# A change to a kernel

A Trainium2 kernel in raw Bass. Each change is traced through the code before it is run; then its result is given, and at the end why.

## The inputs

From the reference program:

~~~python
kernel_name = 'mk_prb_d1_jaxref_r4_e0f608'
~~~

The reference program's inputs, by name, type and shape:

~~~text
L0_attn_x: float32 [2, 2048, 512]
L0_attn_qkv_w: float32 [1536, 512]
L0_attn_qkv_norm_w: float32 [512]
L0_attn_proj_w: float32 [512, 512]
L0_attn_proj_norm_w: float32 [512]
L0_attn_norm_w: float32 [512]
L0_attn_s: float32 [16]
L0_ffn_w_gate: float32 [512, 8]
L0_ffn_w_gate_up: float32 [8, 512, 512]
L0_ffn_w_down: float32 [8, 256, 512]
L0_ffn_w_sh_gate_up: float32 [512, 2048]
L0_ffn_w_sh_down: float32 [1024, 512]
~~~

## The kernel

This version passes the check below. Parts that the changes do not touch are left out, as marked.

~~~python
from contextlib import ExitStack
import concourse.bass as bass
from concourse import mybir
ALU = mybir.AluOpType
ACT = mybir.ActivationFunctionType
AX = mybir.AxisListType
F32 = mybir.dt.float32
F16 = mybir.dt.float16
I32 = mybir.dt.int32
P = 128
DIM = 512
HEADS = 16
# ... lines 13 to 26 left out
EXPERTS = 8
TOPK = 2
FFN = 256
# ... lines 30 to 34 left out
TOKENS = 4096
SLOT_TILES = (TOKENS * TOPK // P + EXPERTS - 1 + 1) // 2 * 2
AHEAD = 4
class Ring:
    BANKS = 3
# ... lines 40 to 44 left out
    def at(cls, name, step):
# ... lines 46 to 50 left out
        q, par, last = step
        i = (cls.LAST if last else cls.STEP).index(name)
        bank = i % cls.BANKS
        here = (cls.LAST if last else cls.STEP)[:i]
# ... lines 55 to 57 left out
    def before(cls, name, step):
# ... lines 59 to 67 left out
        first = isinstance(step[0], int) and step[0] == 0 and step[1] == 0
        names = cls.FRONT if first else cls.STEP
        held = latest(names, len(names) - cls.BANKS + 1 + i % cls.BANKS)
        return held, 0 if held in cls.FRONT else -1
def build(nc, x, qkv_w, qkv_nw, proj_w, proj_nw, norm_w, s, w_gate, w_gu, w_dn, w_sgu, w_sdn, out):
    B, N, C = x.shape
    NCH = N // P
    QKV = qkv_w.shape[0]
    E = w_gate.shape[1]
    QT = QKV // P
    x_steps = x.rearrange("b (n p) c -> n p b c", p=P)
    x1_dram = nc.dram_tensor("x1_dram", [B * N, C], F32, kind="Internal").ap()
# ... lines 80 to 86 stand in the diff
    sgu = w_sgu.rearrange("(k p) (h g c) -> g h p k c", p=P, h=2, c=FFN)
    sdn = w_sdn.rearrange("(g f p) c -> g p f c", p=P, f=FT)
    setup_ctx = ExitStack()
    with ExitStack() as kept:
        def sb(ctx, name, shape, dt=F32):
            return ctx.enter_context(nc.sbuf_tensor(name, shape, dt))
        setup_sems = []
        def sem(ctx, name):
            s_ = ctx.enter_context(nc.semaphore(name))
            if ctx is setup_ctx:
                setup_sems.append(s_)
            return s_
        ident = sb(kept, "ident", [P, P])
        ones = sb(kept, "ones", [P, P])
        logits = sb(kept, "logits", [P, B, NCH, E])
        wmax = sb(kept, "wmax", [P, 4, NCH])
# ... lines 103 to 137 left out
        with setup_ctx as c:
# ... lines 139 to 200 left out
            def _(act):
                with nc.allow_non_contiguous_dma(reason="small vectors laid out as columns"):
                    act.dma_start(s_b[:], s.rearrange("(a h) -> a h", a=1).to_broadcast([P, HEADS])).then_inc(in_small, 16)
# ... lines 204 to 207 left out
                    for dst, src in ((qnw_b, qkv_nw), (nw_b, norm_w), (pnw_b, proj_nw)):
                        act.dma_start(dst[:], src.rearrange("(a h) -> a h", a=1).to_broadcast([P, DIM])).then_inc(in_small, 16)
# ... lines 210 to 230 left out
            def _(pool):
# ... lines 232 to 241 left out
                pool.affine_select(out=minus16[:], in_=minus16[:], compare_op=ALU.not_equal, fill=-1.0, base=0,
                                   pattern=[[-1, P]], channel_multiplier=1).then_inc(ident_ready, 1)
# ... lines 244 to 254 left out
            def _(v):
                steps = [0]
                def link(ins):
                    steps[0] += 1
                    ins.then_inc(dve, 1)
                    v.wait_ge(dve, steps[0])
# ... lines 261 to 288 left out
                v.tensor_reduce(gmax[:], wg[:], AX.XY, ALU.max, apply_absolute_value=True).then_inc(gmax_ready, 1)
# ... lines 290 to 315 left out
            def _(pe):
                pe.wait_ge(ident_ready, 1)
                pe.wait_ge(sums_ready, WPARTS)
                pe.matmul(tot[:], ones[:], asum[:], start=True, stop=True).then_inc(tot_ready, 1)
# ... lines 320 to 341 left out
def attention(nc, ctx, sb, sem, k):
# ... lines 343 to 346 left out
    x_steps, x1_steps, xn_steps, NCH, B = k["x_steps"], k["x1_steps"], k["xn_steps"], k["NCH"], k["B"]
    wmax, xT_dram = k["wmax"], k["xT_dram"]
# ... lines 349 to 355 left out
    with ExitStack() as c:
# ... lines 357 to 406 left out
        full = [sem(c, f"ring_full{i}") for i in range(Ring.BANKS)]
# ... lines 408 to 418 left out
        S = {n: sem(c, n) for n in names.split()}
# ... lines 420 to 434 left out
        READ = {"xnT": "xnT_ready", "rt": "logits_ready", "q": "q_ready", "k": "k_ready", "v": "v_ready",
                "kTr": "kS_ready", "kv": "kvm_ready", "ot": "oT_ready", "onT": "yl_ready", "proj": "x1_ready"}
# ... lines 437 to 447 left out
        def filled(eng, name, st):
            b, n = Ring.at(name, st)
            eng.wait_ge(full[b], n + 1)
            return ring[b]
        @block.sync
        def _(sp):
# ... lines 454 to 466 left out
            def load_weights(q, par):
                n = 2 * q + par
                for w, size, a in zip(flat, PART, START):
                    sp.dma_start(wraw[:, par, a:a + size], w[:, bass.ds(n * size, size)]).then_inc(wraw_in[par], 16)
# ... lines 471 to 502 left out
            for par in range(2):
                sp.wait_ge(xn_out[par], 16 * (NCH // 2))
                sp.wait_ge(x1_out[par], 16 * NCH)
                sp.wait_ge(xT_out[par], 16 * (NCH // 2))
# ... lines 507 to 778 left out
        def _(v):
# ... lines 780 to 782 left out
            def norm_stats(q, par):
# ... lines 784 to 790 left out
                v.tensor_scalar(ve[:, par], var, LN_EPS, None, ALU.add).then_inc(S["ve_ready"], 1)
# ... lines 792 to 796 left out
                v.tensor_scalar(hv2[:, par], hv[:, par], F32_EPS, None, ALU.add).then_inc(S["hv2_ready"], 1)
            def norm(q, par):
# ... lines 799 to 803 left out
                for u in range(B):
                    v.tensor_scalar(xn[:, par, u], xl[:, par, u], mv[:, par, u, 0:1], rstd[:, par, u:u + 1],
                                    ALU.subtract, ALU.mult).then_inc(S["xn_ready"], 1)
# ... lines 807 to 840 left out
            def weight_scales():
# ... lines 842 to 846 left out
                v.wait_ge(S["wmax_ready"], NCH)
                v.tensor_reduce(wtop[:], wmax[:], AX.X, ALU.max).then_inc(S["top_ready"], 1)
# ... lines 849 to 877 left out
            def masked_kv(u, q, par, st):
# ... lines 879 to 881 left out
                v.tensor_tensor(kvm[:, u], bank[:].rearrange("p (g e) -> p g e", g=KT),
                                bmask[:, None, :].to_broadcast([P, KT, P]), ALU.mult).then_inc(S["kvm_ready"], 1)
# ... lines 884 to 901 left out
            def second_norm(u, q, par):
# ... lines 903 to 906 left out
                v.tensor_scalar(z2[:, c1], ss2[:, c1], 1.0 / DIM, F32_EPS, ALU.mult, ALU.add).then_inc(S["z2_ready"], 1)
# ... lines 908 to 917 left out
            def residual(u, q, par, st):
# ... lines 919 to 924 left out
                v.scalar_tensor_tensor(out=x1[:, u], in0=bank[:], scalar=g2[:, c1], in1=xr[:, u],
                                       op0=ALU.mult, op1=ALU.add).then_inc(S["x1_ready"], 1)
# ... lines 927 to 982 left out
        def _(pool):
# ... lines 984 to 988 left out
            def decayed_q(q, par):
                n = 2 * q + par
                pool.wait_ge(S["q_ready"], 2 * n + 2)
                pool.tensor_tensor(qlam[:, par].rearrange("p g (u t) -> p g u t", u=B),
                                   qT[:, par].rearrange("p g (u t) -> p g u t", u=B),
                                   lamq[:, :, None, :].to_broadcast([P, KT, B, P]), ALU.mult
                                   ).then_inc(S["qlam_ready"], 1)
            def update(u, q, par):
                n = 2 * q + par
                pool.wait_ge(S["kvm_ready"], 2 * n + u + 1)
                pool.tensor_tensor(state[:, u], state[:, u], lamT[:, :, None].to_broadcast([P, KT, P]), ALU.mult
                                   ).then_inc(S["decayed"], 1)
                pool.wait_ge(S["decayed"], 2 * n + u + 1)
                pool.tensor_tensor(state[:, u], state[:, u], kvm[:, u], ALU.add).then_inc(state_ready[u], 1)
# ... lines 1003 to 1017 left out
                update(1, q, par)
            run_steps(pool, prologue, step)
            pool.wait_ge(S["top_ready"], 1)
# ... lines 1021 to 1028 stand in the diff
    TT = B * NCH
    UNITS = SLOT_TILES + AHEAD
    raw, raw_in = k["raw"], k["raw_in"]
    wscale, gate_inv, up_inv, out_inv = k["wscale"], k["gate_inv"], k["up_inv"], k["out_inv"]
# ... lines 1033 to 1035 left out
    with ExitStack() as c:
        WG = sb(c, "WG", [P, GROUPS + EXPERTS, KT, 2, 2 * FFN], F16)
        WD = sb(c, "WD", [P, GROUPS + EXPERTS, FT, 2, DIM], F16)
        posi = sb(c, "posi", [P, TOPK, TT], I32)
        slots = sb(c, "slots", [P, UNITS, 2], I32)
        unit_e = sb(c, "unit_e", [P, UNITS], I32)
# ... lines 1042 to 1044 left out
        idx = sb(c, "idx", [P, 2, 1], I32)
        xg = sb(c, "xg", [P, 2, DIM])
        idx_ready = sem(c, "idx_ready")
        xg_in = [sem(c, f"xg_in{i}") for i in range(2)]
        def index(v, q, par):
            r = 2 * q + par
            v.tensor_copy(idx[:, par], slots[:, bass.ds(r, 1), 0]).then_inc(idx_ready, 1)
        def gather(pool, q, par, passed):
            r = 2 * q + par
            wait_apart(pool, idx_ready, r + 1, passed)
            pool.indirect_dma_start(out=xg[:, par], out_offset=None, in_=xn_dram,
                                    in_offset=bass.IndirectOffsetOnAxis(ap=idx[:, par, 0:1], axis=0)
                                    ).then_inc(xg_in[par], 16)
        def at_step(a, n):
            return a[n] if isinstance(n, int) else a[bass.ds(n, 1)][0]
        def load_tokens(sp, half, par, n):
            sp.dma_start(xT[:, par], at_step(xT_dram, n)).then_inc(x_ins[half][par], 16)
            sp.dma_start(x1[:, par], at_step(x1_steps, n)).then_inc(x_ins[half][par], 16)
        def gate_up(pe, gu, x, w, tokens):
            for h in range(2):
                for f in range(FT):
                    a0 = h * FFN + f * P
                    for kk in range(KT):
                        for a, b in PASSES:
                            ins = pe.matmul(gu[:, h, f * tokens:(f + 1) * tokens],
                                            w[:, kk, b, a0:a0 + P],
                                            x[:, kk, a], start=(kk == 0 and (a, b) == PASSES[0]),
                                            stop=(kk == KT - 1 and (a, b) == PASSES[-1]))
            return ins
        def gate_up_rows(pe, gu, bank, x, w, parts):
            done = [(kk, a, b) for kk in range(KT) for a, b in PASSES]
            for i in parts:
                kk, a, b = done[i]
                ins = pe.matmul(gu[bank][:], x(kk, a), w[:, 0, kk, b, :],
                                start=(i == 0), stop=(i == len(done) - 1))
            return ins
        def down(pe, y, act_hl, w, first, last):
            for f in range(FT):
                for a, b in PASSES:
                    ins = pe.matmul(y[:], act_hl[a][:, f, :], w[:, f, b, :] if len(w.shape) == 4 else w[:, 0, f, b, :],
                                    start=(first and f == 0 and (a, b) == PASSES[0]),
# ... lines 1086 to 1091 stand in the diff
                sg = sb(c, f"sg_{half}", [P, FT, B * P])
                actv = sb(c, f"actv_{half}", [P, 2, FT, B * P])
                ah = sb(c, f"ah_{half}", [P, 2, FT, B * P], F16)
                al = sb(c, f"al_{half}", [P, 2, FT, B * P], F16)
                ys = sb(c, f"ys_{half}", [P, B, DIM])
                gu = [c.enter_context(nc.psum_tensor(f"gu{i}_{half}", [P, 2, FT * B * P], F32)) for i in range(2)]
                yp = [c.enter_context(nc.psum_tensor(f"yp{i}_{half}", [P, DIM], F32)) for i in range(2)]
                names = "gu_full act_ready sg_ready ah_ready al_ready y_full y_read sp_passed pool_passed"
                S = {x: sem(c, x) for x in names.split()}
                x_in = x_ins[half]
                y_out = [sem(c, f"y_out{i}") for i in range(B)]
                if half == 0:
                    high = sem(c, "high")
                    split = sem(c, "split")
                    room = WG[:, GROUPS + EXPERTS - 5:].rearrange("p g k s c -> p (g k s c)").bitcast(F32)
                    R, used_room = {}, 0
                    for x, shape in dict(
                            beats=[TT, EXPERTS, EXPERTS], ties=[TT, EXPERTS, EXPERTS], mx=[TT], shifted=[TT, EXPERTS],
                            pexp=[TT, EXPERTS], psum_=[TT], prec=[TT], prob=[TT, EXPERTS], rank=[TT, EXPERTS],
                            chosen=[TOPK, TT, EXPERTS], sel=[TT, EXPERTS], wsel=[TT, EXPERTS], wsum=[TT], wrecip=[TT],
# ... lines 1112 to 1118 stand in the diff
                        names_ = "abc"[:len(shape)]
                        flat_ = room[:, used_room:used_room + size]
                        R[x] = flat_ if len(shape) == 1 else flat_.rearrange(
                            f"p ({' '.join(names_)}) -> p {' '.join(names_)}", **dict(zip(names_[1:], shape[1:])))
                        used_room += size
                    over = room[:, 0:2 * TT * EXPERTS * EXPERTS]
                    R["picked"] = over[:, 0:TOPK * TT * EXPERTS].rearrange("p (k t e) -> p k t e", k=TOPK, t=TT)
                    R["pickedc"] = over[:, TOPK * TT * EXPERTS:2 * TOPK * TT * EXPERTS].rearrange(
# ... lines 1127 to 1134 stand in the diff
                    const_chain = sem(c, "const_chain")
                    shifted_ready = sem(c, "shifted_ready")
# ... lines 1137 to 1146 stand in the diff
                    gy = room[:, 0:2 * B * TOPK].rearrange("p (u i) c -> p u i c", u=B)
                    x1o = room[:, 2 * B * TOPK:2 * B * TOPK + 2 * B].rearrange("p (s u) c -> p s u c", s=2)
                    yo = xg
                    S |= {x: sem(c, x) for x in "gidx_ready ysum_ready own_ready oldsum_ready old_ready".split()}
# ... lines 1151 to 1153 left out
                def run_steps(eng, step):
                    step(0, 0, True, False)
                    step(0, 1, False, False)
                    with eng.Fori(1, HALF // 2 - 1) as q:
                        step(q, 0, False, False)
                        step(q, 1, False, False)
                    step(HALF // 2 - 1, 0, False, False)
                    step(HALF // 2 - 1, 1, False, True)
                def unit(q, par, g):
                    return GROUPS * (2 * q + par) + g
                def early(q, par):
                    return isinstance(q, int) and 2 * q + par < 2
                def pieces(g, late_only):
                    if late_only:
                        late = g - GROUPS // 2
                        return range(late * PIECES // 2, (late + 1) * PIECES // 2) if late >= 0 else ()
                    more = PIECES - GROUPS
                    return range(g + min(g, more), g + 1 + min(g + 1, more))
                block = c.enter_context(nc.Block())
                @block.sync
                def _(sp):
                    def load(q, par):
                        n = 2 * q + par
                        if half == 0 or not (isinstance(n, int) and n == 0):
                            load_tokens(sp, half, par, n + n0)
                        if half == 1:
                            sp.dma_start(x1o[:, par], at_step(x1_steps, n)).then_inc(xo_in[par], 16)
                    def raw_shared(g):
                        sp.wait_ge(split, PIECES * (g - 1))
                        load_group(sp, k, g)
                    def raw_routed(q, par):
                        e = 2 * q + par
                        wait_apart(sp, split, PIECES * (e + GROUPS - 1), S["sp_passed"])
# ... lines 1187 to 1190 left out
                    if half == 0:
                        for g in range(2, GROUPS):
                            raw_shared(g)
                    def step(q, par, first, last):
# ... lines 1195 to 1203 stand in the diff
                                sp.wait_ge(S["y_read"], B * n)
# ... lines 1205 to 1213 stand in the diff
                                dst = at_step(x1_steps, n + n0)
                            else:
                                sp.wait_ge(S["own_ready"], B * n + u + 1)
                                dst = at_step(out_steps, n + n0)
                            sp.dma_start(dst[:, u], ys[:, u]).then_inc(y_out[u], 16)
                            if half == 1:
# ... lines 1220 to 1227 stand in the diff
                            sp.wait_ge(yo_out[u], 16 * HALF)
                @block.tensor
                def _(pe):
                    if half == 0:
                        pe.wait_ge(split, PIECES)
                    pe.wait_ge(x_in[0], 32)
                    gate_up(pe, gu[0], xT[:, 0], WG[:, 0], B * P).then_inc(S["gu_full"], 1)
                    def step(q, par, first, last):
                        n = 2 * q + par
                        for g in range(GROUPS):
                            i = unit(q, par, g)
                            if not (last and g == GROUPS - 1):
                                g1 = (g + 1) % GROUPS
# ... lines 1241 to 1243 left out
                                elif half == 0 and first:
                                    pe.wait_ge(split, PIECES * (g1 + 1))
                                if not (first and g == 0):
                                    pe.wait_ge(S["act_ready"], i)
                                gate_up(pe, gu[g1 % 2], xT[:, p1], WG[:, g1], B * P).then_inc(S["gu_full"], 1)
                            pe.wait_ge(S["al_ready"], i + 1)
                            for u in range(B):
                                if g == 0 and not first:
                                    pe.wait_ge(S["y_read"], B * (n - 1) + u + 1)
                                rows = slice(u * P, (u + 1) * P)
                                ins = down(pe, yp[u], (ah[:, g % 2, :, rows], al[:, g % 2, :, rows]), WD[:, g],
                                           g == 0, g == GROUPS - 1)
                                if g == GROUPS - 1:
                                    ins.then_inc(S["y_full"], 1)
                            if half == 0 and isinstance(i, int) and i == GROUPS:
                                pe.wait_ge(sel_ready, 1)
                                pe.wait_ge(const_ready, 1)
# ... lines 1261 to 1266 stand in the diff
                    def high_part(place, b, i, gu_scale, dn_scale):
                        dst = WG[:, place, i, 0, :] if i < KT else WD[:, place, i - KT, 0, :]
                        act.activation(dst, raw[:, b, i], ACT.Copy, scale=gu_scale if i < KT else dn_scale).then_inc(high, 1)
# ... lines 1270 to 1272 left out
                            high_part(g, g % 2, i, wscale[:, 2:3], wscale[:, 3:4])
                    def high_routed(q, par, i):
                        e = 2 * q + par
                        place = e + GROUPS
                        if i == 0:
                            act.wait_ge(raw_in[par], 48 * (q + 1 + GROUPS // 2))
                        if isinstance(e, int):
                            high_part(place, par, i, wscale[:, 0:1], wscale[:, 1:2])
                            return
                        dst = WG[:, bass.ds(place, 1), i, 0, :] if i < KT else WD[:, bass.ds(place, 1), i - KT, 0, :]
                        act.activation(dst, raw[:, par:par + 1, i], ACT.Copy,
                                       scale=wscale[:, 0:1] if i < KT else wscale[:, 1:2]).then_inc(high, 1)
                    if half == 0:
                        high_group(0)
# ... lines 1287 to 1289 left out
                    def step(q, par, first, last):
                        for g in range(GROUPS):
                            i = unit(q, par, g)
# ... lines 1293 to 1297 left out
                            if half == 0:
                                if first and g < GROUPS - 2:
# ... lines 1300 to 1304 left out
                def _(v):
                    steps = [0]
                    def link(ins):
                        steps[0] += 1
                        ins.then_inc(rc, 1)
                        v.wait_ge(rc, steps[0])
                    def low_part(place, b, i, gu_scale, dn_scale):
                        w = WG[:, place, i] if i < KT else WD[:, place, i - KT]
                        v.scalar_tensor_tensor(out=w[:, 1, :], in0=raw[:, b, i], scalar=gu_scale if i < KT else dn_scale,
                                               in1=w[:, 0, :], op0=ALU.mult, op1=ALU.subtract).then_inc(split, 1)
# ... lines 1315 to 1318 left out
                    def low_routed(q, par, i):
                        e = 2 * q + par
                        v.wait_ge(high, PIECES * (e + GROUPS) + i + 1)
# ... lines 1322 to 1326 left out
                        v.scalar_tensor_tensor(out=w[:, 0, 1, :], in0=raw[:, par, i],
                                               scalar=wscale[:, 0:1] if i < KT else wscale[:, 1:2],
                                               in1=w[:, 0, 0, :], op0=ALU.mult, op1=ALU.subtract).then_inc(split, 1)
# ... lines 1330 to 1337 left out
                    def compare():
                        of, by = R["prob"][:, :, :, None], R["prob"][:, :, None, :]
                        v.wait_ge(const_ready, 1)
# ... lines 1341 to 1345 left out
                    def ranks():
# ... lines 1347 to 1349 left out
                        v.tensor_scalar(R["sel"], R["rank"], float(TOPK), None, ALU.is_lt).then_inc(sel_ready, 1)
                        v.wait_ge(sel_ready, 1)
                    def combine_weights():
                        link(v.tensor_tensor(R["wsel"], R["sel"], R["prob"], ALU.mult))
                        link(v.tensor_reduce(R["wsum"], R["wsel"], AX.X, ALU.add))
                        link(v.reciprocal(R["wrecip"], R["wsum"]))
                        link(v.tensor_tensor(R["comb"], R["wsel"], R["wrecip"][:, :, None].to_broadcast([P, TT, EXPERTS]),
                                             ALU.mult))
                    def positions():
                        v.wait_ge(counts_ready, 1)
                        link(v.tensor_copy(R["tots"], rp[:, 1, :].rearrange("p (t e) -> p t e", e=EXPERTS)))
                        a, b, d = R["tots"], R["cumA"], 1
                        while d < TT:
                            v.tensor_copy(b[:, 0:d], a[:, 0:d])
                            link(v.tensor_tensor(b[:, d:], a[:, d:], a[:, 0:TT - d], ALU.add))
                            a, b, d = b, (R["cumB"] if b is R["cumA"] else R["cumA"]), 2 * d
                        v_counts = a[:, TT - 1]
                        link(v.tensor_tensor(R["used"], v_counts[:, :, None].to_broadcast([P, EXPERTS, TT]),
                                             R["steps128"][:, None, :].to_broadcast([P, EXPERTS, TT]), ALU.is_gt))
                        link(v.tensor_reduce(R["tiles"], R["used"], AX.X, ALU.add))
                        link(v.tensor_tensor(R["before"], R["lower"],
                                             R["tiles"][:, None, :].to_broadcast([P, EXPERTS, EXPERTS]), ALU.mult))
                        link(v.tensor_reduce(R["base"], R["before"], AX.X, ALU.add))
                        v.tensor_tensor(R["ends"], R["base"], R["tiles"], ALU.add)
                        link(v.tensor_tensor(R["pos"], a[:], R["tots"], ALU.subtract))
                        link(v.tensor_tensor(R["pos"], R["pos"], rp[:, 0, :].rearrange("p (t e) -> p t e", e=EXPERTS),
                                             ALU.add))
                        link(v.tensor_scalar(R["base"], R["base"], float(P), None, ALU.mult))
                        link(v.tensor_tensor(R["pos"], R["pos"], R["base"][:, None, :].to_broadcast([P, TT, EXPERTS]),
                                             ALU.add))
                    def send():
# ... lines 1381 to 1395 stand in the diff
                                        ).then_inc(shifted_ready, 1)
                        low_group(0)
                        low_group(1)
                    def token_outputs(q, par):
                        n = 2 * q + par
                        for u in range(B):
# ... lines 1402 to 1404 left out
                            v.scalar_tensor_tensor(out=ys[:, u], in0=yp[u][:], scalar=out_inv[:, 1:2], in1=x1[:, par, u],
                                                   op0=ALU.mult, op1=ALU.add).then_inc(S["y_read"], 1)
                        if half == 1:
                            for u in range(B):
                                v.wait_ge(S["y_read"], B * n + u + 1)
                                v.wait_ge(gy_in[u], 64 * (n + 1))
                                v.tensor_tensor(ys[:, u], ys[:, u], gy[:, u, 0], ALU.add).then_inc(S["ysum_ready"], 1)
                                v.wait_ge(S["ysum_ready"], B * n + u + 1)
                                v.tensor_tensor(ys[:, u], ys[:, u], gy[:, u, 1], ALU.add).then_inc(S["own_ready"], 1)
                    def gather_places(q, par, u):
                        n = 2 * q + par
                        v.wait_ge(gy_in[u], 64 * n)
                        for i, m in enumerate((n + n0, n)):
                            col = posi[:].rearrange("p k (u n) -> p k u n", u=B)[:, :, u, bass.ds(m, 1)]
                            ins = v.tensor_copy(gidx[:, u, TOPK * i:TOPK * (i + 1)], col[:, :, 0])
                        ins.then_inc(S["gidx_ready"], 1)
                    def step(q, par, first, last):
# ... lines 1422 to 1424 left out
                        for g in range(GROUPS):
                            i = unit(q, par, g)
# ... lines 1427 to 1432 left out
                            v.tensor_tensor(al[:, g % 2], actv[:, g % 2], ah[:, g % 2], ALU.subtract
                                            ).then_inc(S["al_ready"], 1)
                            if g == 0 and not first:
                                token_outputs(*((q, 0) if par == 1 else (q - 1, 1)))
                            if half == 0:
                                if first and g < GROUPS - 2:
                                    low_group(g + 2)
                                for piece in pieces(g, early(q, par)):
                                    low_routed(q, par, piece)
# ... lines 1442 to 1449 stand in the diff
                            token_outputs(q, par)
                    run_steps(v, step)
                @block.gpsimd
# ... lines 1453 to 1460 stand in the diff
                        pool.affine_select(out=R["lower"], in_=R["lower"], compare_op=ALU.is_gt, fill=0.0, base=0,
# ... lines 1462 to 1478 stand in the diff
                    def step(q, par, first, last):
                        n = 2 * q + par
                        for u in range(B):
                            if not first:
# ... lines 1483 to 1485 left out
                            for i in range(2 * TOPK):
                                pool.indirect_dma_start(
                                    out=gy[:, u, i], out_offset=None, in_=y_dram,
                                    in_offset=bass.IndirectOffsetOnAxis(ap=gidx[:, u, i:i + 1], axis=0)).then_inc(gy_in[u], 16)
                        for u in range(B):
# ... lines 1491 to 1493 left out
                            pool.tensor_tensor(yo[:, u], x1o[:, par, u], gy[:, u, 2], ALU.add).then_inc(S["oldsum_ready"], 1)
                            pool.wait_ge(S["oldsum_ready"], B * n + u + 1)
                            pool.tensor_tensor(yo[:, u], yo[:, u], gy[:, u, 3], ALU.add).then_inc(S["old_ready"], 1)
                    run_steps(pool, step)
        def routed():
            with ExitStack() as c:
# ... lines 1500 to 1506 left out
                gu = [c.enter_context(nc.psum_tensor(f"rgu{i}", [P, 2 * FFN], F32)) for i in range(2)]
# ... lines 1508 to 1511 left out
                S = {x: sem(c, "r_" + x) for x in names.split()}
# ... lines 1513 to 1521 left out
                def _(sp):
# ... lines 1523 to 1530 left out
                    for par in range(2):
                        sp.wait_ge(y_out[par], 16 * (SLOT_TILES // 2))
                @block.gpsimd
                def _(pool):
# ... lines 1535 to 1541 left out
                    for par in range(2):
                        pool.wait_ge(xg_in[par], 16 * (SLOT_TILES // 2 + 2))
                @block.tensor
                def _(pe):
# ... lines 1546 to 1559 left out
                    gate_up_rows(pe, gu, 0, xs(0), WG[:, place(0)], range(3 * KT)).then_inc(S["gu_full"], 1)
                    def tile(q, par, first, places):
# ... lines 1562 to 1572 left out
                        gate_up_rows(pe, gu, 1 - par, xs(1 - par), WG[:, nxt], REST).then_inc(S["gu_full"], 1)
# ... lines 1574 to 1580 left out
                    def some(h, first):
# ... lines 1582 to 1613 left out
                def _(v):
# ... lines 1615 to 1618 left out
                    def x_low(q, par):
                        r = 2 * q + par
                        v.wait_ge(S["xh_ready"], r + 1)
                        v.scalar_tensor_tensor(out=xh[:, par, 1], in0=xt[:], scalar=X_SCALE, in1=xh[:, par, 0],
                                               op0=ALU.mult, op1=ALU.subtract).then_inc(S["xl_ready"], 1)
# ... lines 1624 to 1629 left out
                    def step(q, par, first):
# ... lines 1631 to 1636 left out
                        v.tensor_tensor(al[:, par], at[par][:], ah[:, par], ALU.subtract).then_inc(S["al_ready"], 1)
# ... lines 1638 to 1664 left out
~~~

## The check

Each version is built for the chip and then run in the instruction-level simulator with its race detector on. The run must end, and the outputs must be finite and agree with the reference within bounds. A version can fail by a data race, a semaphore race, a deadlock, NaN or inf, wrong values, a read of memory that it has not written, or a refusal by the build. The simulator fills memory that was never written with NaN and refuses most reads of bytes that still belong to an earlier tile. The race detector takes semaphore waits and drains, with what follows from them, as order. Queue order serves between TensorE's matmuls and transposes, except in the row-tile case below; on another engine it does not order a compute instruction's write after an earlier compute instruction's read, whatever the distance. It also counts as data races, when nothing orders them, two engines on one PSUM bank and 32-partition quadrant, reads included; two matmuls from different row tiles of one tiling mode into one bank and quadrant; and two Pool instructions in which different Q7 cores both read or both write the same 16 partitions, the cores being counted from each operand's start partition. A wait on an engine's compute instruction covers its earlier compute instructions. Most reads of SBUF or PSUM bytes last written under another tensor's name are refused, padding included.

## Change 1, to the kernel above

~~~diff
--- before.py
+++ after.py
@@ -80,7 +80,6 @@
     xn_dram = nc.dram_tensor("xn_dram", [B * N, C], F32, kind="Internal").ap()
     xT_dram = nc.dram_tensor("xT_dram", [NCH, P, KT, 2, B * P], F16, kind="Internal").ap()
     y_dram = nc.dram_tensor("y_dram", [SLOT_TILES * P, C], F32, kind="Internal").ap()
-    slot_dram = nc.dram_tensor("slot_dram", [(SLOT_TILES + AHEAD) * P, 2], I32, kind="Internal").ap()
     out_steps = out.rearrange("b (n p) c -> n p b c", p=P)
     x1_steps = x1_dram.rearrange("(b n p) c -> n p b c", b=B, p=P)
     xn_steps = xn_dram.rearrange("(b n p) c -> n p b c", b=B, p=P)
@@ -1021,8 +1020,8 @@
             pool.partition_all_reduce(wall[:], wtop[:], P, R_MAX).then_inc(S["all_ready"], 1)
 def experts(nc, sb, sem, k):
     ident, ones, logits, wmax = k["ident"], k["ones"], k["logits"], k["wmax"]
-    x1_steps, out_steps, xT_dram, xn_dram, y_dram, slot_dram = (
-        k[x] for x in "x1_steps out_steps xT_dram xn_dram y_dram slot_dram".split())
+    x1_steps, out_steps, xT_dram, xn_dram, y_dram = (
+        k[x] for x in "x1_steps out_steps xT_dram xn_dram y_dram".split())
     w_gu, w_dn, w_sgu, w_sdn, NCH, B = (k[x] for x in "w_gu w_dn w_sgu w_sdn NCH B".split())
     GROUPS = w_sdn.shape[0] // FFN
     HALF = NCH // 2
@@ -1086,6 +1085,7 @@
                                     stop=(last and f == FT - 1 and (a, b) == PASSES[-1]))
             return ins
         FIRST, REST = range(0, 6), range(6, 3 * KT)
+        PAIRS = TOPK * TT // (GROUPS * (HALF - 4))
         def shared(half):
             n0 = half * HALF
             with ExitStack() as c:
@@ -1112,7 +1112,7 @@
                             comb=[TT, EXPERTS], cumA=[TT, EXPERTS], cumB=[TT, EXPERTS], tots=[TT, EXPERTS],
                             used=[EXPERTS, TT], tiles=[EXPERTS], lower=[EXPERTS, EXPERTS], before=[EXPERTS, EXPERTS],
                             base=[EXPERTS], ends=[EXPERTS], pos=[TT, EXPERTS], posk=[TOPK, TT], unitf=[UNITS],
-                            steps128=[TT], unit_no=[UNITS], earlier=[P]).items():
+                            steps128=[TT], earlier=[P]).items():
                         size = 1
                         for d in shape:
                             size *= d
@@ -1127,8 +1127,18 @@
                         "p (k t e) -> p k t e", k=TOPK, t=TT)
                     R["passed"] = over[:, 2 * TOPK * TT * EXPERTS:2 * TOPK * TT * EXPERTS + UNITS * EXPERTS].rearrange(
                         "p (n e) -> p n e", e=EXPERTS)
-                    payload = sb(c, f"payload_{half}", [P, TOPK, TT, 2], I32)
-                    blank = sb(c, f"blank_{half}", [P, UNITS * 2], I32)
+                    tokens = sb(c, f"tokens_{half}", [P, TOPK * TT])
+                    weights = sb(c, f"weights_{half}", [P, TOPK * TT])
+                    rowi = sb(c, f"rowi_{half}", [P, TOPK * TT], I32)
+                    rowf = sb(c, f"rowf_{half}", [P, TOPK * TT])
+                    tilef = sb(c, f"tilef_{half}", [P, TOPK * TT])
+                    row_no = sb(c, f"row_no_{half}", [P, P])
+                    unit_no = sb(c, f"unit_no_{half}", [P, UNITS])
+                    late = WG[:, GROUPS + EXPERTS - 2:].rearrange("p g k s c -> p (g k s c)").bitcast(F32)
+                    at_row = xg[:].rearrange("p b (m r) -> p b m r", m=PAIRS)
+                    at_unit = late[:, 0:2 * PAIRS * UNITS].rearrange("p (b m n) -> p b m n", b=2, m=PAIRS)
+                    sent = late[:, 2 * PAIRS * UNITS:6 * PAIRS * UNITS].rearrange("p (b m v n) -> p b m v n", b=2, m=PAIRS, v=2)
+                    slot_ps = c.enter_context(nc.psum_tensor("slot_ps", [P, 2, UNITS], F32))
                     rp = c.enter_context(nc.psum_tensor("rp", [P, 2, TT * EXPERTS], F32))
                     rc = sem(c, "routing_chain")
                     const_ready = sem(c, "const_ready")
@@ -1137,10 +1147,14 @@
                     pexp_ready = sem(c, "pexp_ready")
                     sel_ready = sem(c, "sel_ready")
                     counts_ready = sem(c, "counts_ready")
-                    payload_ready = sem(c, "payload_ready")
-                    blank_out = sem(c, "blank_out")
-                    slot_out = sem(c, "slot_out")
-                    slot_in = sem(c, "slot_in")
+                    row_ready = sem(c, "row_ready")
+                    tile_ready = sem(c, "tile_ready")
+                    unit_ready = sem(c, "unit_ready")
+                    sent_ready = sem(c, "sent_ready")
+                    sent_used = sem(c, "sent_used")
+                    slots_ready = sem(c, "slots_ready")
+                    zero_ready = sem(c, "zero_ready")
+                    units_ready = sem(c, "units_ready")
                 else:
                     gidx = sb(c, f"gidx_{half}", [P, B, 2 * TOPK], I32)
                     room = raw[:].rearrange("p b i c -> p (b i) c")
@@ -1195,9 +1209,6 @@
                         n = 2 * q + par
                         if half == 0:
                             raw_routed(q, par)
-                            if last:
-                                sp.wait_ge(slot_out, 16 * TOPK * TT)
-                                sp.dma_start(slots[:], slot_dram.rearrange("(a p) b -> p a b", p=P)).then_inc(slot_in, 16)
                         if not last:
                             q1, p1 = (q, 1) if par == 0 else (q + 1, 0)
                             if not first:
@@ -1205,9 +1216,6 @@
                                 if half == 1:
                                     sp.wait_ge(S["old_ready"], B * n)
                             load(q1, p1)
-                        if first and half == 0:
-                            sp.wait_ge(const_ready, 1)
-                            sp.dma_start(slot_dram.rearrange("(p a) b -> p (a b)", p=P), blank[:]).then_inc(blank_out, 16)
                         for u in range(B):
                             if half == 0:
                                 sp.wait_ge(S["y_read"], B * n + u + 1)
@@ -1220,8 +1228,6 @@
                                 sp.wait_ge(S["old_ready"], B * n + u + 1)
                                 sp.dma_start(at_step(out_steps, n)[:, u], yo[:, u]).then_inc(yo_out[u], 16)
                     run_steps(sp, step)
-                    if half == 0:
-                        sp.wait_ge(slot_in, 16)
                     for u in range(B):
                         sp.wait_ge(y_out[u], 16 * HALF)
                         if half == 1:
@@ -1261,6 +1267,19 @@
                                 flat = R["sel"].rearrange("p t e -> p (t e)")
                                 pe.matmul(rp[:, 0, :], R["earlier"], flat, start=True, stop=True)
                                 pe.matmul(rp[:, 1, :], ones[:], flat, start=True, stop=True).then_inc(counts_ready, 1)
+                            if half == 0 and isinstance(i, int) and i == 2 * GROUPS - 1:
+                                pe.wait_ge(zero_ready, 1)
+                                pe.matmul(slot_ps[:].rearrange("p b n -> p (b n)"), ones[:],
+                                          sent[:, 0, 0].rearrange("p b n -> p (b n)"), start=True, stop=False,
+                                          skip_group_check=True).then_inc(sent_used, 1)
+                            if half == 0 and not isinstance(i, int):
+                                c_ = unit(q, par, g) - 2 * GROUPS
+                                pe.wait_ge(sent_ready, c_ + 1)
+                                for m in range(PAIRS):
+                                    ins = pe.matmul(slot_ps[:].rearrange("p b n -> p (b n)"), at_row[:, g % 2, m],
+                                                    sent[:, g % 2, m].rearrange("p b n -> p (b n)"), start=False, stop=False,
+                                                    skip_group_check=True)
+                                ins.then_inc(sent_used, 1)
                     run_steps(pe, step)
                 @block.scalar
                 def _(act):
@@ -1381,15 +1400,34 @@
                         whole = [P, TOPK, TT, EXPERTS]
                         v.tensor_tensor(R["picked"], R["chosen"], R["pos"][:, None].to_broadcast(whole), ALU.mult)
                         link(v.tensor_tensor(R["pickedc"], R["chosen"], R["comb"][:, None].to_broadcast(whole), ALU.mult))
-                        v.tensor_reduce(payload[:].bitcast(F32)[:, :, :, 1], R["pickedc"], AX.X, ALU.add)
+                        v.tensor_reduce(weights[:].rearrange("p (k t) -> p k t", k=TOPK), R["pickedc"], AX.X, ALU.add)
                         link(v.tensor_reduce(R["posk"], R["picked"], AX.X, ALU.add))
-                        v.tensor_copy(posi[:], R["posk"]).then_inc(payload_ready, 1)
+                        link(v.tensor_copy(posi[:], R["posk"]))
+                        link(v.tensor_single_scalar(rowi[:], posi[:].rearrange("p k t -> p (k t)"), P - 1,
+                                                    ALU.bitwise_and))
+                        v.tensor_copy(rowf[:], rowi[:]).then_inc(row_ready, 1)
+                        v.wait_ge(row_ready, 1)
+                        link(v.tensor_tensor(tilef[:], R["posk"].rearrange("p k t -> p (k t)"), rowf[:], ALU.subtract))
+                        v.tensor_scalar(tilef[:], tilef[:], 1.0 / P, None, ALU.mult).then_inc(tile_ready, 1)
+                    def place_pairs(q, par, g):
+                        chunk = GROUPS * (2 * (q - 1) + par) + g
+                        some, b = bass.ds(PAIRS * chunk, PAIRS), g % 2
+                        if g == 0 and par == 0:
+                            v.wait_ge(sent_used, chunk + 1)
+                        else:
+                            v.wait_ge(sent_used, chunk)
+                        v.tensor_tensor(at_row[:, b], row_no[:, None, :].to_broadcast([P, PAIRS, P]),
+                                        rowf[:, some][:, :, None].to_broadcast([P, PAIRS, P]), ALU.is_equal)
+                        v.tensor_tensor(at_unit[:, b], unit_no[:, None, :].to_broadcast([P, PAIRS, UNITS]),
+                                        tilef[:, some][:, :, None].to_broadcast([P, PAIRS, UNITS]), ALU.is_equal
+                                        ).then_inc(unit_ready, 1)
                     def unit_experts():
                         full = [P, UNITS, EXPERTS]
                         link(v.tensor_tensor(R["passed"], R["ends"][:, None, :].to_broadcast(full),
-                                             R["unit_no"][:, :, None].to_broadcast(full), ALU.is_le))
+                                             unit_no[:, :, None].to_broadcast(full), ALU.is_le))
                         link(v.tensor_reduce(R["unitf"], R["passed"], AX.X, ALU.add))
-                        v.tensor_scalar(unit_e[:], R["unitf"], float(EXPERTS - 1), float(GROUPS), ALU.min, ALU.add)
+                        v.tensor_scalar(unit_e[:], R["unitf"], float(EXPERTS - 1), float(GROUPS), ALU.min, ALU.add
+                                        ).then_inc(units_ready, 1)
                     if half == 0:
                         link(v.tensor_reduce(R["mx"], lg, AX.X, ALU.max))
                         v.tensor_tensor(R["shifted"], lg, R["mx"][:, :, None].to_broadcast([P, TT, EXPERTS]), ALU.subtract
@@ -1442,8 +1480,13 @@
                             if half == 0 and isinstance(i, int) and i < 2 * GROUPS:
                                 (probabilities, compare, compare_equal, ranks, combine_weights, positions, send,
                                  unit_experts)[i]()
+                            if half == 0 and not isinstance(i, int):
+                                place_pairs(q, par, g)
                             if half == 0 and last and g == 1:
-                                v.wait_ge(slot_in, 16)
+                                v.wait_ge(sent_used, TOPK * TT // PAIRS + 1)
+                                v.tensor_copy(slots[:].bitcast(F32)[:, :, 1], slot_ps[:, 1])
+                                v.tensor_copy(slots[:, :, 0], slot_ps[:, 0]).then_inc(slots_ready, 1)
+                                v.wait_ge(slots_ready, 1)
                                 index(v, 0, 0)
                                 index(v, 0, 1)
                         if last:
@@ -1453,8 +1496,7 @@
                 def _(pool):
                     if half == 0:
                         pool.memset(R["earlier"], 1.0)
-                        pool.memset(R["lower"], 1.0)
-                        pool.memset(blank[:], 0).then_inc(const_chain, 1)
+                        pool.memset(R["lower"], 1.0).then_inc(const_chain, 1)
                         pool.wait_ge(const_chain, 1)
                         pool.affine_select(out=R["earlier"], in_=R["earlier"], compare_op=ALU.is_gt, fill=0.0, base=0,
                                            pattern=[[1, P]], channel_multiplier=-1)
@@ -1462,17 +1504,28 @@
                                            pattern=[[1, EXPERTS], [-1, EXPERTS]], channel_multiplier=0)
                         pool.iota(R["steps128"], [[P, TT]], base=0, channel_multiplier=0,
                                   allow_small_or_imprecise_dtypes=True)
-                        pool.iota(R["unit_no"], [[1, UNITS]], base=0, channel_multiplier=0,
+                        pool.iota(unit_no[:], [[1, UNITS]], base=0, channel_multiplier=0,
                                   allow_small_or_imprecise_dtypes=True)
-                        pool.iota(payload[:, :, :, 0], [[0, TOPK], [NCH * P, B], [P, NCH]], base=0, channel_multiplier=1
-                                  ).then_inc(const_ready, 1)
-                        pool.wait_ge(payload_ready, 1)
-                        pool.wait_ge(blank_out, 16)
-                        for kk in range(TOPK):
-                            for t in range(TT):
-                                pool.indirect_dma_start(
-                                    out=slot_dram, out_offset=bass.IndirectOffsetOnAxis(ap=posi[:, kk, t:t + 1], axis=0),
-                                    in_=payload[:, kk, t, :], in_offset=None).then_inc(slot_out, 16)
+                        pool.iota(row_no[:], [[1, P]], base=0, channel_multiplier=0,
+                                  allow_small_or_imprecise_dtypes=True)
+                        pool.iota(tokens[:], [[0, TOPK], [NCH * P, B], [P, NCH]], base=0, channel_multiplier=1,
+                                  allow_small_or_imprecise_dtypes=True).then_inc(const_ready, 1)
+                        pool.wait_ge(units_ready, 1)
+                        pool.memset(sent[:, 0, 0], 0.0).then_inc(zero_ready, 1)
+                        def place_pairs(q, par, g):
+                            chunk = GROUPS * (2 * (q - 1) + par) + g
+                            some, b = bass.ds(PAIRS * chunk, PAIRS), g % 2
+                            wide = [P, PAIRS, UNITS]
+                            pool.wait_ge(unit_ready, chunk + 1)
+                            pool.tensor_tensor(sent[:, b, :, 0], at_unit[:, b],
+                                               tokens[:, some][:, :, None].to_broadcast(wide), ALU.mult)
+                            pool.tensor_tensor(sent[:, b, :, 1], at_unit[:, b],
+                                               weights[:, some][:, :, None].to_broadcast(wide), ALU.mult
+                                               ).then_inc(sent_ready, 1)
+                        with pool.Fori(1, HALF // 2 - 1) as q:
+                            for par in range(2):
+                                for g in range(GROUPS):
+                                    place_pairs(q, par, g)
                         for par in range(2):
                             gather(pool, 0, par, S["pool_passed"])
                         return
~~~

### Trace

1. Diff in order.
 - `slot_dram` goes, from the tensor and from the `experts` unpacking.
 - `PAIRS` is new. `unit_no` leaves `R`.
 - `payload` and `blank` become `tokens`, `weights`, `rowi`, `rowf`, `tilef`, `row_no`, `unit_no`. The views `late`, `at_unit`, `sent` lie in WG and `at_row` lies in xg. PSUM gains `slot_ps`.
 - Semaphores `payload_ready`, `blank_out`, `slot_out`, `slot_in` go. `row_ready`, `tile_ready`, `unit_ready`, `sent_ready`, `sent_used`, `slots_ready`, `zero_ready`, `units_ready` come.
 - sync loses the slot DMAs and their waits.
 - PE gains a zero matmul and the chunk matmuls.
 - Vector gains new code in `send`, `place_pairs`, a `units_ready` increment and the slots copy.
 - Pool loses the scatter and gains iotas, a memset and `place_pairs`.

2. Constants. TOKENS = 4096, so TT = 32. With B = 2, NCH = 16 and HALF = 8. Eight routing functions are indexed by `i < 2 * GROUPS`, so GROUPS = 4. KT = 4, FT = 2, PIECES = 6. SLOT_TILES = 72 and UNITS = 76. PAIRS = 64 // (4*4) = 4. `Fori(1, 3)` gives steps n = 2..5, hence 16 chunks of 4 columns, and all 64 are covered.

3. Do the views fit? One WG place is 4*2*512 F16 = 8192 bytes = 2048 F32. `late` starts at place 12-2 = 10. `at_unit` takes late 0..608 (b0 0..304, b1 304..608). `sent` takes 608..1824 (b0 608..1216, b1 1216..1824). The end, 1824, is below 2048, so everything is in place 10, the place of expert 6. `at_row` is 2*4*128 = 1024 F32, exactly xg.

4. Does `late` hit live routing scratch? `room` starts at place 7, so late 0 is room 6144. Summing the dict in order, wsel starts at 5984, comb ends at 6560, cumA at 6816, cumB at 7072, and pos spans 7736..7992. The Pool memset follows `pool.wait_ge(units_ready, 1)`, after the last reader `unit_experts`. Vector's `at_unit` writes begin a step later. The sel and earlier matmuls ran at unit 4. Closed.

5. PSUM. gu takes two pairs of 4 KiB (4 banks), yp 2, slot_ps 1 and rp 1, which makes 8 banks. The zero matmul has `start=True` and covers all 152 columns and 128 partitions. Later ones have `start=False` and add, because the bits stay set in that bank, as the Trainium skill's PSUM page describes. Placement of a 608-byte tensor ahead of rp depends on the allocator, which is not shown. By the sum, eight banks suffice.

6. Semaphore values. The zero matmul brings `sent_used` to 1 and chunk c brings it to c+2. Vector waits for c before chunk c, which means chunk c-2 is consumed. Chunk 0 waits for 1, chunk 1 for 1, chunk 8 for 9, chunk 15 for 15. Pool's reuse of `sent` follows `unit_ready`, and so that wait. The end wait is 64/4+1 = 17. The counts agree.

7. Deadlock? At unit 8+c PE waits `sent_ready` c+1 after `down`. Vector's `place_pairs` in the same unit needs gu_full of that unit, issued earlier, and at g = 0 y_full from the previous step's down, also issued earlier. The raw load follows y_read, which precedes `low_routed` on vector. No cycle shows.

8. First reads. `tilef` ends with `tile_ready`, which nobody waits on. `unit_experts` links afterwards, and a wait on an engine's later compute instruction covers its earlier compute instructions, so `tilef` is covered. Pool reads `weights` and `tokens` after `units_ready`, and vector had passed `const_ready`. Values: `tilef` = (pos - pos mod 128)/128 is exact, and the one-hot product puts token and weight into row and tile. Blank slots come out 0, as before.

9. Who else writes place 10? `high_routed` uses `place = e + GROUPS` with e = 2q+par, so expert 6 is written in step 6 (q = 3, par 0), the first step after the Fori. `pieces(0, False)` = range(0, 2), so at g = 0 (unit 24) the scalar engine writes pieces 0 and 1. Piece 0, half 0 is late 0..256. Piece 1, half 0 is bytes 2048..3072, late 512..768. The vector low part of piece 0 is late 256..512.

10. Is chunk 15 finished with those bytes? Chunk 15 is step 5, g = 3 (unit 23), b = 1. Pool reads `at_unit[:, 1]`, late 304..608. Scalar piece 1 overlaps 512..608 and the vector low piece 0 overlaps 304..512. What does scalar wait for at unit 24? Its data comes from gate_up(24), gu_full 25. In PE's unit 23 that is issued before `down` and before `pe.wait_ge(sent_ready, 16)`. It covers chunk 14 (unit 22) but not chunk 15.

11. Does the raw load supply the order? Scalar waits `raw_in[0]` for expert 6. sync issues that after `split` 6*9 = 54 (expert 4's low parts) and after step 5's `y_read` 12. `y_read` comes from `token_outputs` of step 5, behind y_full from `down` of unit 23, which PE also issues before chunk 15's wait. Vector's own waits there do not include `sent_used` 17; that stands at last step, g = 1. The `ah` and `al` reuse needs only down(22), covered by gu_full 25. The first PE signal that follows chunk 15 is gu_full 26, whose consumer is unit 25.

12. Vector's low piece 0 in step 6 waits `high` 6*10+1, a scalar count, again with no path from Pool's chunk 15 read. Vector signalled `unit_ready` 16 to Pool, but nothing returns before that write. The printed lines leave Pool's reads of `at_unit[:, 1]` unordered with both writes. Lines 1293 to 1297 and 1427 to 1432 are left out. Being unchanged, they cannot name a sent semaphore, though a wait for gu_full 26 there cannot be excluded.

13. Remaining places. At g = 1, piece 2 (late 1024..1280) overlaps `sent` b1, but by then gu_full 26 follows chunk 15. xg is regathered only after `idx_ready`, behind `sent_used` 17. SBUF grows by 2096 - 1120 = 976 bytes, and the total cannot be formed.

14. Weighing. Arithmetic, counts and deadlock close. The unclosed place is place 10, reused for expert 6 one unit after chunk 15, with no wait linking Pool's last read to it. A detector that works from waits should report it however long the raw load takes in practice. A data race is forecast, with the unseen waits as the main doubt.

Verdict before the run: it fails with a data race (chance of passing: 24 in 100).

### Result

The version failed with a data race.

~~~text
RaceCondition: Single-core race (core 0)
WRITE(WG) without proper synchronization with prior op READ(WG) which is Pool instruction #193, but this WRITE is only synchronized with Pool instructions through #191.
Prior Instruction I-6856 :  PL TensorTensor out=[dt.float32@WG_set+21772:[[24576, 128], [152, 4], [1, 76]]] in=[dt.float32@WG_set+20784:[[24576, 128], [1, 304]], dt.float32@weights_0_set:R[Pool_tmp_6857][[64, 128], [1, 4], [0, 76]]] op=AluOpType.mult  update:S[sent_ready]++1
Current Instruction I-5989 : ACT Activation out=[dt.float16@WG_set+41984:[[49152, 128], [1, 512]]] in=[dt.float32@raw_set+512:[[6144, 128], [1, 512]], 0, dt.float32@wscale_set:[[4, 128], [1, 1]], 0] func=ActivationFunctionType.Copy  update:S[high]++1
~~~

## Trying a fix

Step 10 found it: ACT's write at 41984 is expert 6's piece 1, late 512 to 768; Pool #193 is chunk 15's second product, reading `at_unit[:, 1]` from 20784, late 304. Through #191 means chunk 14. Place 11 also cures step 12's low-part writes without another wait.

~~~diff
--- before.py
+++ after.py
@@ -1135,5 +1135,5 @@
                     row_no = sb(c, f"row_no_{half}", [P, P])
                     unit_no = sb(c, f"unit_no_{half}", [P, UNITS])
-                    late = WG[:, GROUPS + EXPERTS - 2:].rearrange("p g k s c -> p (g k s c)").bitcast(F32)
+                    late = WG[:, GROUPS + EXPERTS - 1:].rearrange("p g k s c -> p (g k s c)").bitcast(F32)
                     at_row = xg[:].rearrange("p b (m r) -> p b m r", m=PAIRS)
                     at_unit = late[:, 0:2 * PAIRS * UNITS].rearrange("p (b m n) -> p b m n", b=2, m=PAIRS)
~~~

The views need 1824 of place 11's 2048 F32 values. Expert 7 enters that place from unit 28, whose gu_full 29 follows PE's wait for `sent_ready` 16. `earlier` now shares late 0 to 100, but its matmul ends before `counts_ready`, which Vector waits for before chunk 0. Totals and semaphore counts stay. The left-out waits and a hidden fault in the slots copy or the PSUM layout remain as risks. Chance of passing: 84 in 100.

The patched version passed the check.

The run confirms the move to place 11 in the simulator; the patched version was not run on a chip. It cures the fault: expert 7's writes come after the last chunk's reads through waits already in the code, so no wait is added and the new placement scheme stays whole. That scalar waits for gu_full 29 rests on left-out lines. Separate storage for `at_unit` and `sent` would also do, if SBUF has room, which the printed lines do not settle.

## Why change 1 failed

Reuse of bytes across engines needs an order, by semaphore waits or drains and what follows from them, from the last reader to the next writer. The message applies that rule, and the Trainium skill's architecture overview calls unsynchronised concurrent access a real hazard. Before the change, place 10 held only routing scratch, last used many units before expert 6. A chip could corrupt the slot table, though the raw load makes losing the race unlikely (not run).

The trace in hindsight. The forecast of a data race was right. Steps 9 and 10 decided it, with the byte ranges and cover through chunk 14 only, and they hold.

Steps 10 to 12 rested partly on left-out waits. The message settles the scalar one: no wait there covers chunk 15. It does not name vector's low piece 0 from step 12; in the patched version expert 6's parts no longer touch the views. The PSUM placement doubt in step 5 and the SBUF total in step 13 are settled for the build and simulator, since the patched version passes.

To carry over. When scratch views are laid in a buffer that a later loop refills, find the first refill of each overlapped byte range and check that it is ordered, directly or through other engines, after the last access of those bytes. A signal that an engine issues before its wait for a chunk does not by itself show that the chunk's reads are done.
